# A change to a kernel

A Trainium2 kernel in raw Bass. Each change is traced through the code before it is run; then its result is given, and at the end why.

## The inputs

The reference program's inputs, by name, type and shape:

~~~text
x: float32 [64, 64, 512]
itok_B_0_6: int32 [64]
L0_cond_W: float32 [512, 512]
L0_cond_A: float32 [8, 16, 512]
L0_cond_Bm: float32 [8, 512, 16]
L0_cond_scalings: float32 [8]
L0_ffn_Wsh_up: float32 [2, 512, 256]
L0_ffn_Wsh_down: float32 [2, 256, 512]
L0_ffn_Wrt_up: float32 [16, 512, 256]
L0_ffn_Wrt_down: float32 [16, 256, 512]
L0_ffn_W_router: float32 [512, 16]
~~~

## The kernel

This version passes the check below. Parts that the changes do not touch are left out, as marked.

~~~python
from contextlib import ExitStack
import concourse.bass as bass
from concourse import mybir
F32 = mybir.dt.float32
BF16 = mybir.dt.bfloat16
F16 = mybir.dt.float16
I32 = mybir.dt.int32
U32 = mybir.dt.uint32
ALU = mybir.AluOpType
ACT = mybir.ActivationFunctionType
AX_X = mybir.AxisListType.X
RMAX = bass.bass_isa.ReduceOp.max
P = 128
B, S, H = 64, 64, 512
TOK = B * S
HK = H // P
D = 256
DM = D // P
E_SH, E_RT = 2, 16
K_TOP = 2
# ... lines 21 to 23 left out
CHUNK = 256
NT = CHUNK // P
NB = CHUNK // S
NC = TOK // CHUNK
TT = TOK // P
EM = E_SH * DM
EARLY = 4
LATE = NC - EARLY
NJ = (TOK * K_TOP + E_RT * (P - 1)) // P
# ... lines 33 to 35 left out
WU, WD = HK * D, DM * H
UP_HI, UP_LO, DN_HI, DN_LO = 0, WU, 2 * WU, 2 * WU + WD
WE = 2 * (WU + WD)
SPLITS = 2 * (E_RT + 1)
A_HALF = NC // 2
SCALED = SH_UP, SH_DN, RT_UP, RT_DN, C_EARLY, C_ALL = range(6)
SH_FIRST, SH_REST, ROUTED = range(3)
# ... lines 43 to 47 left out
def adaln_moe_kernel(nc, xT, x_rows, idx, WT, AT, BmT, scal, sh_up, sh_dn, rt_w, w_r, out):
    ctx = ExitStack()
    with ctx:
        def sb(name, shape, dt=F32):
            return ctx.enter_context(nc.sbuf_tensor(name, shape, dt))
        def sem(name):
            return ctx.enter_context(nc.semaphore(name))
        def sems(name, n=2):
            return [sem(f"{name}{s}") for s in range(n)]
        xc_dram = nc.dram_tensor("xc_dram", [TOK, H], F32, kind="Internal").ap()
        xcT_dram = nc.dram_tensor("xcT_dram", [NC, P, HK * CHUNK], F32, kind="Internal").ap()
        s_dram = nc.dram_tensor("s_dram", [TOK, H], F32, kind="Internal").ap()
        r_dram = nc.dram_tensor("r_dram", [NJ * P, H], F32, kind="Internal").ap()
        shw = sb("shw", [P, E_SH, WE], F16)
        rtw = sb("rtw", [P, E_RT + 1, WE], F16)
# ... lines 63 to 65 left out
        condT_in = spare[:, 0:HK * CHUNK]
        xres = spare[:, HK * CHUNK:].rearrange("p (t h) -> p t h", t=NT)
        act_in = [sb(f"act_in{s}", [P, HK, CHUNK]) for s in range(2)]
        rows = [sb(f"rows{s}", [P, NT, H]) for s in range(2)]
        hid = [sb(f"hid{s}", [P, HK, CHUNK]) for s in range(2)]
        xam = [sb(f"xam{s}", [P, CHUNK]) for s in range(2)]
        actT = [v[:].rearrange("p k t -> p (k t)").bitcast(F16).rearrange("p (a k t) -> p a k t", a=2, k=HK) for v in act_in]
        hidT = [v[:].rearrange("p k t -> p (k t)").bitcast(F16).rearrange("p (a k t) -> p a k t", a=2, k=EM) for v in hid]
        tmp = sb("tmp", [P, EM * CHUNK])
# ... lines 75 to 77 left out
        def carve(sizes):
            at, views = 0, []
            for shape, dt in sizes:
                n = 1
                for d in shape:
                    n *= d
                words = n * (4 if dt is F32 else 2) // 4
                v = region[:, at:at + words]
                at += words
                if dt is not F32:
                    v = v.bitcast(dt)
                if len(shape) == 2:
                    v = v.rearrange("p (a b) -> p a b", a=shape[0])
                if len(shape) == 3:
                    v = v.rearrange("p (a b c) -> p a b c", a=shape[0], b=shape[1])
                views.append(v)
            assert at <= HK * H + HK * AR + H + HK * E_RT
            return views
        wt, at_, bmt, wr = carve([((HK, H), F32), ((HK, AR), F32), ((H,), F32), ((HK, E_RT), F32)])
        ex, acc0, acc1, pref, past = carve([((TT, E_RT + 1), F32), ((TT, E_RT), F32), ((TT, E_RT), F32),
                                            ((TT, E_RT), F32), ((NJ, E_RT), BF16)])
        inv_bufs = carve([((GRP, P), BF16), ((GRP, NJ), BF16), ((GRP, 2, NJ), BF16)] * 2)
# ... lines 100 to 106 stand in the diff
        iota_p = sb("iota_p", [P, P], BF16)
        iota_j = sb("iota_j", [P, NJ])
        iota_e = sb("iota_e", [P, E_RT])
        tile_no = sb("tile_no", [P, TT])
        part_i = sb("part_i", [P, 1], I32)
# ... lines 112 to 123 left out
        gate = sb("gate", [P, K_TOP, TT])
# ... lines 125 to 133 left out
        pos = sb("pos", [P, K_TOP, TT], I32)
# ... lines 135 to 143 left out
        c_chunk = sb("c_chunk", [P, NC])
        largest = sb("largest", [P, len(SCALED)])
        largest_all = sb("largest_all", [P, len(SCALED)])
        expo = sb("expo", [P, len(SCALED)], I32)
        neg_expo = sb("neg_expo", [P, len(SCALED)], I32)
        scale = sb("scale", [P, len(SCALED)], I32)
        unscale = sb("unscale", [P, len(SCALED)], I32)
        un_up, to_mid, un_dn = sb("un_up", [P, 3]), sb("to_mid", [P, 3]), sb("un_dn", [P, 3])
# ... lines 152 to 158 stand in the diff
        UP, DOWN = bank[1:3], bank[3:5]
        R_XT, R_UP, R_MT, R_DN = [bank[0], bank[5]], bank[6:8], bank[1:3], bank[3:5]
        w_cond, w_shared = sem("w_cond"), sem("w_shared")
        w_loaded = sems("w_loaded", 4)
# ... lines 163 to 171 stand in the diff
        act_loaded, act_used = sems("act_loaded"), sem("act_used")
        xa_ready, xam_ready = sem("xa_ready"), sem("xam_ready")
        cond_ready, rows_ready = sem("cond_ready"), sem("rows_ready")
        xpose_ready, condT_ready = sem("xpose_ready"), sem("condT_ready")
        rows_stored, condT_stored = sems("rows_stored"), sems("condT_stored")
        logit_ready, logit_copied, best_ready = sem("logit_ready"), sem("logit_copied"), sem("best_ready")
        place_found, top_ready = sem("place_found"), sem("top_ready")
        onehot_ready, prefix_ready = sem("onehot_ready"), sem("prefix_ready")
        shifted_ready, exp_ready = sem("shifted_ready"), sem("exp_ready")
        place_ready, place_used, sorted_ready = sem("place_ready"), sem("place_used"), sem("sorted_ready")
        up_ready, gelu_ready = sem("up_ready"), sem("gelu_ready")
        down_ready, shared_ready = sem("down_ready"), sem("shared_ready")
        x_loaded, sum_ready = sem("x_loaded"), sem("sum_ready")
        idx_first, idx_ready = sem("idx_first"), sem("idx_ready")
        xg_loaded = sems("xg_loaded")
        xgT_psum, xgT_ready = sem("xgT_psum"), sem("xgT_ready")
        r_up_ready, r_gelu_ready = sem("r_up_ready"), sem("r_gelu_ready")
# ... lines 189 to 197 stand in the diff
        def chunk_rows(dram, c):
            return dram[bass.ds(c * CHUNK, CHUNK), :].rearrange("(t p) h -> p t h", p=P)
        def chunk_T(dram, c):
# ... lines 201 to 224 stand in the diff
                sp.dma_start(dst, src).then_inc(w_cond, 16)
            sp.dma_start(sc_col[:], scal).then_inc(w_cond, 16)
            sp.dma_start(idx_b[:], idx.partition_broadcast(P)).then_inc(w_cond, 16)
            for c in range(2):
                sp.dma_start(flat(act_in[c][:]), chunk_T(xT, c)).then_inc(act_loaded[c], 16)
# ... lines 230 to 233 left out
            def cond_chunk(i, s, more):
                c = 2 * i + s
                if more:
                    sp.wait_ge(act_used, c + 1)
                    sp.dma_start(flat(act_in[s][:]), chunk_T(xT, c + 2)).then_inc(act_loaded[s], 16)
                sp.wait_ge(rows_ready, NT * c + NT)
                sp.dma_start(chunk_rows(xc_dram, c), rows[s][:]).then_inc(rows_stored[s], 16)
                sp.wait_ge(condT_ready, NT * c + NT)
                sp.dma_start(chunk_T(xcT_dram, c), flat(hid[s][:])).then_inc(condT_stored[s], 16)
            with sp.Fori(0, E_RT // 4 - 1) as i:
                for s in range(2):
                    cond_chunk(i, s, True)
                    sp.wait_ge(w_split, 2)
                    for r in (2 * s, 2 * s + 1):
                        n = 4 * i + r
                        sp.wait_ge(lot_max_ready, n + 1)
                        sp.dma_start(arrived(n + 5), rt_w[:, bass.ds(n + 4, 1), :].rearrange("p a n -> p (a n)")).then_inc(w_loaded[r], 16)
# ... lines 251 to 317 stand in the diff
                nc.gpsimd.iota(dst, [[1, n]], base=0, channel_multiplier=0,
                               allow_small_or_imprecise_dtypes=True).then_inc(iotas, 1)
            nc.gpsimd.iota(part_i[:], [[0, 1]], base=0, channel_multiplier=1).then_inc(iotas, 1)
# ... lines 321 to 332 left out
            def reduce_max(n, a, b):
                pool.wait_ge(largest_ready, n)
                nc.gpsimd.partition_all_reduce(largest_all[:, a:b], largest[:, a:b], P, RMAX).then_inc(reduced, 1)
            reduce_max(1, SH_UP, RT_UP)
            reduce_max(2, RT_UP, C_ALL)
            def add_x(i, s):
                c = 2 * i + s
# ... lines 340 to 356 stand in the diff
            def gather(i, s, first):
                j = 2 * i + s
                copied = idx_first if first else idx_ready
                if not first:
                    pool.wait_ge(xgT_psum, j - 1)
                nc.gpsimd.tensor_copy(slot_idx[s][:], tok[:, bass.ds(j, 1)]).then_inc(copied, 1)
                pool.wait_ge(sorted_ready, 1)
                pool.wait_ge(copied, j + 1 if first else j - 1)
                nc.gpsimd.indirect_dma_start(
                    out=xg[s], out_offset=None, in_=xc_dram,
                    in_offset=bass.IndirectOffsetOnAxis(ap=slot_idx[s][:].bitcast(U32), axis=0),
# ... lines 368 to 402 stand in the diff
                nc.scalar.activation(dst, src, ACT.Copy, scale=col(scale, n).bitcast(F32)).then_inc(w_half, 1)
            def high_routed(e):
                act.wait_ge(w_split, 2 * e + 1)
# ... lines 406 to 415 stand in the diff
                    act.wait_ge(rows_stored[s], 16 * i)
                    act.wait_ge(c_chunk_ready, c - 1)
# ... lines 418 to 472 stand in the diff
            def r_high(j, s):
                act.wait_ge(xgT_psum, j + 1)
                nc.scalar.activation(xgT[s][:, 0], R_XT[s][:].rearrange("p (k t) -> p k t", k=HK), ACT.Copy,
                                     scale=col(scale, C_ALL).bitcast(F32)).then_inc(xgT_half, 1)
            def r_rows(j, i, s, first=False):
                if not first:
                    act.wait_ge(rrow_stored[s], 16 * i)
                act.wait_ge(r_dn_ready, j + 1)
                nc.scalar.activation(rrow[s], R_DN[s][:], ACT.Copy, scale=col(un_dn, ROUTED)).then_inc(rrow_ready, 1)
# ... lines 482 to 494 left out
                r_gelu(2 * i + 2, 0)
                r_high(2 * i + 3, 1)
                r_rows(2 * i + 1, i, 1)
# ... lines 498 to 515 stand in the diff
            def link(ins):
                steps[0] += 1
# ... lines 518 to 525 left out
            def mask_xa(c, s):
                dve.wait_ge(xa_ready, c + 1)
                nc.vector.tensor_tensor(
                    xam[s][:].rearrange("p (b t) -> p b t", b=NB), XA[:, 0:CHUNK].rearrange("p (b t) -> p b t", b=NB),
                    mask[:, bass.ds(c * NB, NB)].unsqueeze(2).to_broadcast([P, NB, S]), ALU.mult,
                ).then_inc(xam_ready, 1)
            def cond_T(c, i, s, first=False):
                if not first:
                    dve.wait_ge(condT_stored[s], 16 * i)
                for t in range(NT):
                    dve.wait_ge(xpose_ready, NT * c + t + 1)
                    nc.vector.tensor_copy(hid[s][:, :, t * P:(t + 1) * P],
                                          XPOSE[t][:].rearrange("p (k t) -> p k t", k=HK)).then_inc(condT_ready, 1)
            def top(c, s):
                dve.wait_ge(logit_ready, c + 1)
                nc.vector.tensor_copy(lg_c[s][:], LOGIT[:, 0:NT * E_RT].rearrange("p (t e) -> p t e", t=NT)).then_inc(logit_copied, 1)
                dve.wait_ge(logit_copied, c + 1)
                nc.vector.tensor_copy(lg[:, bass.ds(c * NT, NT), :], lg_c[s][:])
                for t in range(NT):
                    nc.vector.max(best_c[s][:, t, :], lg_c[s][:, t, :]).then_inc(best_ready, 1)
                dve.wait_ge(best_ready, c * NT + NT)
                nc.vector.tensor_copy(best[:, bass.ds(c * NT, NT), :], best_c[s][:, :, 0:K_TOP])
                for t in range(NT):
                    nc.vector.max_index(best_i_c[s][:, t, :], best_c[s][:, t, :], lg_c[s][:, t, :]).then_inc(place_found, 1)
                dve.wait_ge(place_found, c * NT + NT)
                nc.vector.tensor_copy(chosen[:, :, bass.ds(c * NT, NT)],
                                      best_i_c[s][:, :, 0:K_TOP].rearrange("p t r -> p r t")).then_inc(top_ready, 1)
            def row_max(c, s):
# ... lines 554 to 560 stand in the diff
                    nc.vector.tensor_reduce(lot_max[:, :, bass.ds(e, 1)].rearrange("p u a -> p (u a)"),
                                            arrived(e + 1).rearrange("p (u n) -> p u n", u=2), AX_X, ALU.max,
                                            apply_absolute_value=True).then_inc(lot_max_ready, 1)
            def scales(n, a, b):
                dve.wait_ge(reduced, n)
                link(nc.vector.tensor_scalar(expo[:, a:b], largest_all[:, a:b].bitcast(I32), 255 * EXP_ONE, None, ALU.bitwise_and))
                link(nc.vector.tensor_scalar(neg_expo[:, a:b], expo[:, a:b], float(30 * EXP_ONE), -1.0, ALU.max, ALU.mult))
                link(nc.vector.tensor_scalar(unscale[:, a:b], neg_expo[:, a:b], -1.0, float(-TOP * EXP_ONE), ALU.mult, ALU.add))
                nc.vector.tensor_scalar(scale[:, a:b], neg_expo[:, a:b], float((TOP + 2 * BIAS) * EXP_ONE), None,
                                        ALU.add).then_inc(scale_ready, 1)
            def result_scales(n, c, up, dn):
                link(nc.vector.tensor_tensor(col(un_up, n), col(unscale, c).bitcast(F32), col(unscale, up).bitcast(F32), ALU.mult))
                nc.vector.tensor_scalar(col(to_mid, n).bitcast(I32), col(un_up, n).bitcast(I32), -1.0,
                                        float((2 * BIAS - HEAD) * EXP_ONE), ALU.mult, ALU.add)
                nc.vector.scalar_tensor_tensor(col(un_dn, n), col(un_up, n), float(1 << HEAD), col(unscale, dn).bitcast(F32),
                                               ALU.mult, ALU.mult).then_inc(un_ready, 1)
            def low(dst, src, n, hi, half):
                dve.wait_ge(w_half, half)
                nc.vector.scalar_tensor_tensor(dst, src, col(scale, n).bitcast(F32), hi, ALU.mult, ALU.subtract).then_inc(w_split, 1)
            def low_routed(e):
                def part(at):
# ... lines 582 to 639 stand in the diff
                                    ALU.subtract).then_inc(shifted_ready, 1)
            for r in range(K_TOP):
# ... lines 642 to 652 stand in the diff
            link(nc.vector.tensor_tensor(gate[:, 1, :], gate[:, 0, :], ex[:, :, E_RT], ALU.mult))
            dve.wait_ge(prefix_ready, 1)
            link(nc.vector.tensor_copy(acc0, TOT[:].rearrange("p (t e) -> p t e", t=TT)))
            src, dst, d = acc0, acc1, 1
            while d < TT:
                nc.vector.tensor_copy(dst[:, 0:d, :], src[:, 0:d, :])
                link(nc.vector.tensor_tensor(dst[:, d:, :], src[:, d:, :], src[:, :TT - d, :], ALU.add))
                src, dst, d = dst, src, 2 * d
# ... lines 661 to 678 left out
            for r in range(K_TOP):
                link(nc.vector.tensor_tensor(acc0, oh[r][:], pref, ALU.mult))
                link(nc.vector.tensor_reduce(pos_f[:, r, :], acc0, AX_X, ALU.add))
            link(nc.vector.tensor_copy(pos[:], pos_f[:]))
            link(nc.vector.tensor_scalar(hi_i[:], pos[:], P.bit_length() - 1, None, ALU.logical_shift_right))
# ... lines 684 to 689 stand in the diff
                    dve.wait_ge(place_used, g - 1)
                nc.vector.tensor_tensor(in_part[s], iota_p[:].unsqueeze(1).to_broadcast([P, GRP, P]),
# ... lines 692 to 705 left out
            def split_midT(j, s):
                dve.wait_ge(midT_psum, j + 1)
                src = R_MT[s][:, 0:D].rearrange("p (m t) -> p m t", m=DM)
                nc.vector.tensor_scalar(midT[s][:, 0], src, col(to_mid, ROUTED), None, ALU.mult).then_inc(midT_half, 1)
                dve.wait_ge(midT_half, j + 1)
                nc.vector.scalar_tensor_tensor(midT[s][:, 1], src, col(to_mid, ROUTED), midT[s][:, 0],
                                               ALU.mult, ALU.subtract).then_inc(midT_ready, 1)
            low_xgT(0, 0)
            with dve.Fori(0, NJ // 2 - 1) as i:
                low_xgT(2 * i + 1, 1)
                split_midT(2 * i, 0)
                low_xgT(2 * i + 2, 0)
                split_midT(2 * i + 1, 1)
# ... lines 719 to 749 stand in the diff
            def cond_products(c, i, s, first=False):
                pe.wait_ge(act_loaded[s], 16 * (i + 1))
                if not first:
                    pe.wait_ge(xam_ready, c)
                for k in range(HK):
                    last = mm(XA[:, 0:CHUNK], at_[:, k, :], act_in[s][:, k, :], start=(k == 0), stop=(k == HK - 1))
                last.then_inc(xa_ready, 1)
                for t in range(NT):
                    if not first:
                        pe.wait_ge(rows_ready, NT * c - NT + t + 1)
                    for k in range(HK):
                        last = mm(COND[t][:], act_in[s][:, k, t * P:(t + 1) * P], wt[:, k, :], start=(k == 0), stop=False)
# ... lines 762 to 766 left out
            def cond_transposes(c, s, first=False):
                for t in range(NT):
# ... lines 769 to 771 left out
                    for k in range(HK):
                        last = nc.tensor.transpose(XPOSE[t][:, k * P:(k + 1) * P], rows[s][:, t, k * P:(k + 1) * P], ident[:])
                    last.then_inc(xpose_ready, 1)
            def router_products(c, s, first=False):
# ... lines 776 to 778 left out
                for t in range(NT):
                    for k in range(HK):
                        last = mm(LOGIT[:, t * E_RT:(t + 1) * E_RT], hid[s][:, k, t * P:(t + 1) * P], wr[:, k, :],
# ... lines 782 to 959 left out
~~~

## The check

Each version is built for the chip and then run in the instruction-level simulator with its race detector on. The run must end, and the outputs must be finite and agree with the reference within bounds. A version can fail by a data race, a semaphore race, a deadlock, NaN or inf, wrong values, a read of memory that it has not written, or a refusal by the build. The simulator fills memory that was never written with NaN and refuses most reads of bytes that still belong to an earlier tile. The race detector takes semaphore waits and drains, with what follows from them, as order. Queue order serves between TensorE's matmuls and transposes, except in the row-tile case below; on another engine it does not order a compute instruction's write after an earlier compute instruction's read, whatever the distance. It also counts as data races, when nothing orders them, two engines on one PSUM bank and 32-partition quadrant, reads included; two matmuls from different row tiles of one tiling mode into one bank and quadrant; and two Pool instructions in which different Q7 cores both read or both write the same 16 partitions, the cores being counted from each operand's start partition. A wait on an engine's compute instruction covers its earlier compute instructions. Most reads of SBUF or PSUM bytes last written under another tensor's name are refused, padding included.

## Change 1, to the kernel above

~~~diff
--- before.py
+++ after.py
@@ -100,7 +100,13 @@
         in_part, in_tile, in_val = inv_bufs[0::3], inv_bufs[1::3], inv_bufs[2::3]
         routed_bufs = carve([((H,), F32), ((2, HK, P), F16), ((H,), F32)] * 2)
         xg, xgT, rrow = routed_bufs[0::3], routed_bufs[1::3], routed_bufs[2::3]
-        c_s, c_r0, c_r1 = carve([((H,), F32)] * 6)[0::3], carve([((H,), F32)] * 6)[1::3], carve([((H,), F32)] * 6)[2::3]
+        late = rtw[:].rearrange("p e n -> p (e n)").bitcast(F32)
+        assert (NC + 3 * K_TOP) * NT * H <= E_RT * WE // 2
+        def sum_rows(c, n=1):
+            return late[:, bass.ds(c * NT * H, n * NT * H)].rearrange("p (t h) -> p t h", h=H)
+        def routed_row(slot, r, t):
+            at = ((NC + slot * K_TOP + r) * NT + t) * H
+            return late[:, at:at + H]
         ident = sb("ident", [P, P])
         lower = sb("lower", [P, P], BF16)
         ones = sb("ones", [P, P], BF16)
@@ -152,7 +158,7 @@
         def col(v, n):
             return v[:, n:n + 1]
         slot_idx = [sb(f"slot_idx{s}", [P, 1], I32) for s in range(2)]
-        row_idx = [sb(f"row_idx{s}", [P, K_TOP], I32) for s in range(2)]
+        row_idx = [sb(f"row_idx{s}", [P, K_TOP, NT], I32) for s in range(3)]
         bank = [ctx.enter_context(nc.psum_tensor(f"bank{i}", [P, 512], F32)) for i in range(8)]
         XA, COND, XPOSE, LOGIT = bank[0], bank[1:3], bank[3:5], bank[5]
         PRE, TOT, INV = bank[6], bank[7], bank[0]
@@ -163,9 +169,8 @@
         lot_max_ready, largest_ready, reduced, scale_ready, un_ready = (
             sem("lot_max_ready"), sem("largest_ready"), sem("reduced"), sem("scale_ready"), sem("un_ready"))
         w_half, w_split, c_chunk_ready = sem("w_half"), sem("w_split"), sem("c_chunk_ready")
-        condT_loaded, condT_scaled, condT_half, actT_ready = (
-            sem("condT_loaded"), sem("condT_scaled"), sem("condT_half"), sem("actT_ready"))
-        gelu_scaled, hid_half, hid_ready = sem("gelu_scaled"), sem("hid_half"), sem("hid_ready")
+        condT_loaded, condT_half, actT_ready = sem("condT_loaded"), sem("condT_half"), sem("actT_ready")
+        hid_half, hid_ready = sem("hid_half"), sem("hid_ready")
         xgT_half, midT_half = sem("xgT_half"), sem("midT_half")
         iotas, masks, consts = sem("iotas"), sem("masks"), sem("consts")
         v_step = sem("v_step")
@@ -189,9 +194,12 @@
         midT_psum, midT_ready = sem("midT_psum"), sem("midT_ready")
         r_dn_ready, rrow_ready = sem("r_dn_ready"), sem("rrow_ready")
         rrow_stored = sems("rrow_stored")
-        c_idx_first, c_idx_ready = sem("c_idx_first"), sem("c_idx_ready")
-        c_s_loaded, c_r_loaded = sems("c_s_loaded"), sems("c_r_loaded")
-        c_half, c_ready, c_stored = sem("c_half"), sem("c_ready"), sems("c_stored")
+        c_idx_first, c_idx_ready, e_idx_first, e_idx_ready = (
+            sem("c_idx_first"), sem("c_idx_ready"), sem("e_idx_first"), sem("e_idx_ready"))
+        y_loaded, e_loaded, c_r_loaded = sems("y_loaded"), sem("e_loaded"), sems("c_r_loaded", 3)
+        half_weighed, weighed, e_half_weighed, e_weighed = (
+            sem("half_weighed"), sem("weighed"), sem("e_half_weighed"), sem("e_weighed"))
+        out_stored, e_stored = sem("out_stored"), sem("e_stored")
         block = ctx.enter_context(nc.Block())
         def flat(ap):
             return ap.rearrange("p k t -> p (k t)")
@@ -201,24 +209,10 @@
             return dram[bass.ds(c, 1)].rearrange("a p n -> p (a n)")
         def tile_rows(dram, n):
             return dram[bass.ds(n * P, P), :]
-        def parts(eng, prog, hi, lo, src, half, n, done):
-            eng.tensor_copy(hi, src).then_inc(half, 1)
-            prog.wait_ge(half, n)
-            eng.tensor_tensor(lo, src, hi, ALU.subtract).then_inc(done, 1)
-        def condT_of(first):
+        def condT_of(first=False):
             return tmp[:] if first else condT_in
-        def split_condT(eng, prog, c, s, first=False):
-            prog.wait_ge(condT_scaled, c + 1)
-            if not first:
-                prog.wait_ge(up_ready, EM * c - EM)
-            parts(eng, prog, actT[s][:, 0], actT[s][:, 1], condT_of(isinstance(c, int) and c == 0).rearrange("p (k t) -> p k t", k=HK),
-                  condT_half, c + 1, actT_ready)
-        def split_hid(eng, prog, c, s, first=False):
-            prog.wait_ge(gelu_scaled, c + 1)
-            if not first:
-                prog.wait_ge(down_ready, NT * c - NT)
-            parts(eng, prog, hidT[s][:, 0], hidT[s][:, 1], tmp[:].rearrange("p (k t) -> p k t", k=EM),
-                  hid_half, c + 1, hid_ready)
+        def by_block(v):
+            return v.rearrange("p (k t) -> p k t", k=HK)
         @block.sync
         def _(sp):
             for dst, src in ((at_, AT), (wt, WT), (bmt, BmT), (wr, w_r)):
@@ -251,67 +245,68 @@
             with sp.Fori(E_RT // 4 - 1, A_HALF - 1) as i:
                 for s in range(2):
                     cond_chunk(i, s, True)
-            sp.wait_ge(condT_stored[0], 16)
-            sp.dma_start(condT_of(True), chunk_T(xcT_dram, 0)).then_inc(condT_loaded, 16)
-            for s in range(2):
-                cond_chunk(A_HALF - 1, s, False)
-            def load_condT(c):
-                sp.dma_start(condT_in, chunk_T(xcT_dram, c)).then_inc(condT_loaded, 16)
+            def load_condT(c, first=False):
+                sp.dma_start(condT_of(first), chunk_T(xcT_dram, c)).then_inc(condT_loaded, 16)
             def load_x(c):
                 sp.dma_start(xres, chunk_rows(x_rows, c)).then_inc(x_loaded, 16)
+            sp.wait_ge(condT_stored[0], 16)
+            load_condT(0, first=True)
+            cond_chunk(A_HALF - 1, 0, False)
             sp.wait_ge(w_split, SPLITS)
-            for s in range(2):
-                sp.wait_ge(condT_stored[s], 16 * A_HALF)
-            sp.wait_ge(condT_scaled, 1)
+            sp.wait_ge(condT_half, 1)
+            sp.wait_ge(condT_stored[1], 16)
             load_condT(1)
             load_x(0)
-            def shared_chunk(i, s, ahead=2):
-                c = 2 * i + s
-                if ahead == 2:
-                    sp.wait_ge(actT_ready, c + 2)
-                    load_condT(c + 2)
+            cond_chunk(A_HALF - 1, 1, False)
+            for s in range(2):
+                sp.wait_ge(condT_stored[s], 16 * A_HALF)
+            def next_condT(c):
+                sp.wait_ge(actT_ready, c + 2)
+                load_condT(c + 2)
+            next_condT(0)
+            for c in range(EARLY):
+                if c + 1 < EARLY:
+                    next_condT(c + 1)
                 sp.wait_ge(sum_ready, c + 1)
-                sp.dma_start(chunk_rows(s_dram, c), rows[s][:]).then_inc(rows_stored[s], 16)
-                if ahead:
+                sp.dma_start(chunk_rows(s_dram, c), rows[c % 2][:]).then_inc(rows_stored[c % 2], 16)
+                if c + 1 < EARLY:
                     load_x(c + 1)
-            for c in range(EARLY):
-                shared_chunk(c // 2, c % 2)
             with sp.Fori(0, NJ // 2) as i:
                 for s in range(2):
                     j = 2 * i + s
                     sp.wait_ge(rrow_ready, j + 1)
                     sp.dma_start(tile_rows(r_dram, j), rrow[s]).then_inc(rrow_stored[s], 16)
-            def sum_loads(k, first=False):
-                for s in range(2):
-                    n = 2 * k + s
-                    if not first:
-                        sp.wait_ge(c_stored[s], 16 * k)
-                    sp.dma_start(c_s[s], tile_rows(s_dram, n)).then_inc(c_s_loaded[s], 16)
-            def sum_stores(k):
-                for s in range(2):
-                    n = 2 * k + s
-                    sp.wait_ge(c_ready, n + 1)
-                    sp.dma_start(tile_rows(out, n), c_s[s]).then_inc(c_stored[s], 16)
-            def late_chunk(i, s, ahead=2, first=False):
-                k = 2 * i + s - EARLY
-                sp.wait_ge(rows_stored[s], 16 * (A_HALF + i - EARLY // 2 + 1))
-                sum_loads(k, first)
-                shared_chunk(i, s, ahead)
-                sum_stores(k)
-            sp.wait_ge(xgT_psum, NJ)
-            for s in range(2):
-                late_chunk(EARLY // 2, s, first=(s == 0))
+            def load_y(c, s):
+                sp.dma_start(sum_rows(c), chunk_rows(x_rows, c)).then_inc(y_loaded[s], 16)
+            def late_loads(i, s):
+                next_condT(2 * i + s)
+                sp.wait_ge(y_loaded[s], 16 * (i - EARLY // 2 + 1))
+                load_y(2 * i + s + 2, s)
+            def store_sums(i, s):
+                c = 2 * i + s
+                sp.wait_ge(shared_ready, NT * c + NT)
+                sp.dma_start(chunk_rows(out, c), sum_rows(c)).then_inc(out_stored, 16)
+            sp.wait_ge(r_dn_ready, NJ)
+            for s in range(2):
+                load_y(EARLY + s, s)
+            for s in range(2):
+                late_loads(EARLY // 2, s)
+            for s in range(2):
+                sp.wait_ge(rows_stored[s], 16 * (A_HALF + EARLY // 2))
+            sp.dma_start(sum_rows(0, EARLY), s_dram[0:EARLY * CHUNK, :].rearrange("(t p) h -> p t h", p=P)).then_inc(e_loaded, 16)
+            for s in range(2):
+                store_sums(EARLY // 2, s)
             with sp.Fori(EARLY // 2 + 1, A_HALF - 1) as i:
                 for s in range(2):
-                    late_chunk(i, s)
-            for s in range(2):
-                late_chunk(A_HALF - 1, s, 1 - s)
-            for k in range(LATE, NC):
-                sp.wait_ge(rows_stored[k % 2], 16 * (A_HALF + k // 2 + 1))
-                sum_loads(k)
-                sum_stores(k)
-            for s in range(2):
-                sp.wait_ge(c_stored[s], 16 * NC)
+                    late_loads(i, s)
+                    store_sums(i, s)
+                k = i - (EARLY // 2 + 1)
+                sp.wait_ge(e_weighed, k + 1)
+                sp.dma_start(chunk_rows(out, k), sum_rows(k)).then_inc(e_stored, 16)
+            for s in range(2):
+                store_sums(A_HALF - 1, s)
+            sp.wait_ge(out_stored, 16 * LATE)
+            sp.wait_ge(e_stored, 16 * EARLY)
         @block.gpsimd
         def _(pool):
             def iota(dst, n):
@@ -340,17 +335,22 @@
                 pool.wait_ge(shared_ready, NT * c + NT)
                 pool.wait_ge(x_loaded, 16 * (c + 1))
                 nc.gpsimd.tensor_tensor(rows[s][:], rows[s][:], xres, ALU.add).then_inc(sum_ready, 1)
-            for c in range(EARLY + 2):
-                if c < 2:
-                    pool.wait_ge(act_used, NC - 1 + c)
-                if c <= EARLY:
-                    split_condT(nc.gpsimd, pool, c, c % 2, first=c < 2)
-                if c == 1:
-                    reduce_max(3, C_ALL, C_ALL + 1)
-                if 1 <= c <= EARLY:
-                    split_hid(nc.gpsimd, pool, c - 1, (c - 1) % 2, first=c < 3)
-                if c >= 2:
-                    add_x((c - 2) // 2, c % 2)
+            def low_condT(c):
+                pool.wait_ge(condT_half, c + 1)
+                nc.gpsimd.tensor_tensor(actT[c % 2][:, 1], by_block(condT_of(c == 0)), actT[c % 2][:, 0],
+                                        ALU.subtract).then_inc(actT_ready, 1)
+            def low_hid(c):
+                pool.wait_ge(hid_half, c + 1)
+                nc.gpsimd.tensor_tensor(hidT[c % 2][:, 1], by_block(tmp[:]), hidT[c % 2][:, 0],
+                                        ALU.subtract).then_inc(hid_ready, 1)
+            low_condT(0)
+            low_condT(1)
+            reduce_max(3, C_ALL, C_ALL + 1)
+            for c in range(EARLY):
+                low_hid(c)
+                low_condT(c + 2)
+                if c:
+                    add_x((c - 1) // 2, (c - 1) % 2)
             pool.wait_ge(sorted_ready, 1)
             for s in range(2):
                 pool.wait_ge(rows_stored[s], 16 * A_HALF)
@@ -368,35 +368,38 @@
                 ).then_inc(xg_loaded[s], 16)
             for s in range(2):
                 gather(0, s, True)
+            add_x((EARLY - 1) // 2, (EARLY - 1) % 2)
             with pool.Fori(1, NJ // 2) as i:
                 for s in range(2):
                     gather(i, s, False)
-            def gather_back(k, first):
-                copied = c_idx_first if first else c_idx_ready
-                for s in range(2):
-                    n = 2 * k + s
-                    if not first:
-                        pool.wait_ge(c_ready, n - 1)
-                    nc.gpsimd.tensor_copy(row_idx[s][:], pos[:, :, bass.ds(n, 1)].rearrange("p r a -> p (r a)")).then_inc(copied, 1)
-                    pool.wait_ge(sorted_ready, 1)
-                    pool.wait_ge(copied, n + 1 if first else n - 1)
-                    for r, dst in enumerate((c_r0, c_r1)):
+            def gather_back(c, slot, copied, n):
+                nc.gpsimd.tensor_copy(row_idx[slot][:], pos[:, :, bass.ds(c * NT, NT)]).then_inc(copied, 1)
+                pool.wait_ge(sorted_ready, 1)
+                pool.wait_ge(copied, n)
+                for r in range(K_TOP):
+                    for t in range(NT):
                         nc.gpsimd.indirect_dma_start(
-                            out=dst[s], out_offset=None, in_=r_dram,
-                            in_offset=bass.IndirectOffsetOnAxis(ap=row_idx[s][:, r:r + 1].bitcast(U32), axis=0),
-                        ).then_inc(c_r_loaded[s], 16)
-            pool.wait_ge(r_up_ready, NJ)
+                            out=routed_row(slot, r, t), out_offset=None, in_=r_dram,
+                            in_offset=bass.IndirectOffsetOnAxis(ap=row_idx[slot][:, r, t:t + 1].bitcast(U32), axis=0),
+                        ).then_inc(c_r_loaded[slot], 16)
+            def gather_late(c, s):
+                pool.wait_ge(weighed, c - EARLY - 1)
+                gather_back(c, s, c_idx_ready, c - EARLY - 1)
+            def gather_early(k):
+                pool.wait_ge(e_weighed, k)
+                gather_back(k, 2, e_idx_ready, k)
+            pool.wait_ge(r_dn_ready, NJ)
             for s in range(2):
                 pool.wait_ge(rrow_stored[s], 16 * (NJ // 2))
             for s in range(2):
-                gather_back(s, s == 0)
-                add_x(EARLY // 2, s)
-            with pool.Fori(EARLY // 2 + 1, A_HALF) as i:
-                for s in range(2):
-                    gather_back(2 * i + s - EARLY, False)
-                    add_x(i, s)
-            for k in range(LATE, NC):
-                gather_back(k, False)
+                gather_back(EARLY + s, s, c_idx_first, s + 1)
+            gather_back(0, 2, e_idx_first, 1)
+            with pool.Fori(EARLY // 2 + 1, A_HALF - 2) as i:
+                for s in range(2):
+                    gather_late(2 * i + s, s)
+                gather_early(i - EARLY // 2)
+            for c in range(NC - 4, NC):
+                gather_late(c, c % 2)
         @block.scalar
         def _(act):
             def high(dst, src, n):
@@ -406,10 +409,17 @@
                 high(rtw[:, bass.ds(e, 1), UP_HI:UP_HI + WU].rearrange("p a n -> p (a n)"), arrived(e + 1)[:, 0:WU], RT_UP)
                 act.wait_ge(w_split, 2 * e + 2)
                 high(rtw[:, bass.ds(e, 1), DN_HI:DN_HI + WD].rearrange("p a n -> p (a n)"), arrived(e + 1)[:, WU:], RT_DN)
-            def scale_condT(c, n=C_ALL):
+            def high_condT(c, s, n=C_ALL, early=False):
                 act.wait_ge(condT_loaded, 16 * (c + 1))
-                v = condT_of(isinstance(c, int) and c == 0)
-                nc.scalar.activation(v, v, ACT.Copy, scale=col(scale, n).bitcast(F32)).then_inc(condT_scaled, 1)
+                if early and c < 2:
+                    act.wait_ge(act_used, NC - 1 + c)
+                else:
+                    act.wait_ge(up_ready, EM * c - EM)
+                src, by = condT_of(early and c == 0), col(scale, n).bitcast(F32)
+                last = nc.scalar.activation(actT[s][:, 0], by_block(src), ACT.Copy, scale=by)
+                if early:
+                    last = nc.scalar.activation(src, src, ACT.Copy, scale=by)
+                last.then_inc(condT_half, 1)
             def cond_rows(i, s, first=False):
                 c = 2 * i + s
                 if not first:
@@ -418,55 +428,64 @@
                 for t in range(NT):
                     act.wait_ge(cond_ready, NT * c + t + 1)
                     nc.scalar.copy(rows[s][:, t, :], COND[t][:]).then_inc(rows_ready, 1)
-            cond_rows(0, 0, first=True)
-            cond_rows(0, 1, first=True)
+            for s in range(2):
+                cond_rows(0, s, first=True)
             act.wait_ge(scale_ready, 1)
             high(shw[:, :, UP_HI:UP_HI + WU], arrived(0).rearrange("p (e n) -> p e n", e=E_SH), SH_UP)
             high(shw[:, :, DN_HI:DN_HI + WD], spare.rearrange("p (e n) -> p e n", e=E_SH), SH_DN)
-            cond_rows(1, 0)
             with act.Fori(1, A_HALF // 2) as i:
-                cond_rows(i, 1)
-                cond_rows(i + 1, 0)
+                for s in range(2):
+                    cond_rows(i, s)
             act.wait_ge(scale_ready, 2)
             with act.Fori(A_HALF // 2, A_HALF - 1) as i:
-                cond_rows(i, 1)
+                for s in range(2):
+                    for n in range(2):
+                        high_routed(4 * i - NC + 2 * s + n)
+                    cond_rows(i, s)
+            for s in range(2):
                 for n in range(2):
-                    high_routed(4 * i - NC + n)
-                cond_rows(i + 1, 0)
-                for n in range(2):
-                    high_routed(4 * i - NC + 2 + n)
-            scale_condT(0, C_EARLY)
-            cond_rows(A_HALF - 1, 1)
-            for n in range(4):
-                high_routed(E_RT - 4 + n)
+                    high_routed(E_RT - 4 + 2 * s + n)
+                if s:
+                    high_condT(0, 0, C_EARLY, early=True)
+                cond_rows(A_HALF - 1, s)
             act.wait_ge(shifted_ready, 1)
             nc.scalar.activation(ex, ex, ACT.Exp).then_inc(exp_ready, 1)
-            def gelus(c, n=SH_REST, first=False):
-                if not first:
+            def gelus(c, s, n=SH_REST, early=False):
+                if early and c == 0:
+                    act.wait_ge(actT_ready, 1)
+                else:
                     act.wait_ge(hid_ready, c)
                 for em in range(EM):
                     act.wait_ge(up_ready, EM * c + em + 1)
                     nc.scalar.activation(tmp[:, em * CHUNK:(em + 1) * CHUNK], UP[em % 2][:, 0:CHUNK], ACT.Gelu,
                                          scale=col(un_up, n)).then_inc(gelu_ready, 1)
+                if early and c < 2:
+                    act.wait_ge(condT_stored[s], 16 * A_HALF)
+                else:
+                    act.wait_ge(down_ready, NT * c - NT)
                 act.wait_ge(gelu_ready, EM * c + EM)
-                nc.scalar.activation(tmp[:], tmp[:], ACT.Copy, scale=col(to_mid, n)).then_inc(gelu_scaled, 1)
-            def shared_rows(i, s, n=SH_REST):
-                c = 2 * i + s
+                last = nc.scalar.activation(hidT[s][:, 0], by_block(tmp[:]), ACT.Copy, scale=col(to_mid, n))
+                if early:
+                    last = nc.scalar.activation(tmp[:], tmp[:], ACT.Copy, scale=col(to_mid, n))
+                last.then_inc(hid_half, 1)
+            def shared_rows(c):
+                i, s, n = c // 2, c % 2, SH_FIRST
                 act.wait_ge(rows_stored[s], 16 * (A_HALF + i))
                 for t in range(NT):
                     act.wait_ge(down_ready, NT * c + t + 1)
                     nc.scalar.activation(rows[s][:, t, :], DOWN[t][:], ACT.Copy, scale=col(un_dn, n)).then_inc(shared_ready, 1)
             act.wait_ge(un_ready, 1)
-            scale_condT(1, C_EARLY)
-            act.wait_ge(actT_ready, 1)
-            gelus(0, SH_FIRST, first=True)
-            for c in range(1, EARLY):
-                if c + 1 == EARLY:
-                    act.wait_ge(un_ready, 3)
-                scale_condT(c + 1, C_EARLY if c + 1 < EARLY else C_ALL)
-                gelus(c, SH_FIRST)
-                shared_rows((c - 1) // 2, (c - 1) % 2, SH_FIRST)
-            shared_rows((EARLY - 1) // 2, (EARLY - 1) % 2, SH_FIRST)
+            high_condT(1, 1, C_EARLY, early=True)
+            act.wait_ge(c_chunk_ready, NC)
+            for c in range(EARLY):
+                gelus(c, c % 2, SH_FIRST, early=True)
+                if c + 2 == EARLY:
+                    act.wait_ge(scale_ready, 3)
+                high_condT(c + 2, c % 2, C_EARLY if c + 2 < EARLY else C_ALL, early=True)
+                if c:
+                    shared_rows(c - 1)
+            shared_rows(EARLY - 1)
+            act.wait_ge(un_ready, 3)
             def r_gelu(j, s):
                 act.wait_ge(r_up_ready, j + 1)
                 nc.scalar.activation(mid[s], R_UP[s][:, 0:D], ACT.Gelu, scale=col(un_up, ROUTED)).then_inc(r_gelu_ready, 1)
@@ -498,18 +517,16 @@
             r_gelu(NJ - 1, 1)
             r_rows(NJ - 2, NJ // 2 - 1, 0)
             r_rows(NJ - 1, NJ // 2 - 1, 1)
-            scale_condT(EARLY + 1)
-            gelus(EARLY)
-            with act.Fori(EARLY // 2, A_HALF - 1) as i:
-                scale_condT(2 * i + 2)
-                gelus(2 * i + 1)
-                shared_rows(i, 0)
-                scale_condT(2 * i + 3)
-                gelus(2 * i + 2)
-                shared_rows(i, 1)
-            gelus(NC - 1)
-            shared_rows(A_HALF - 1, 0)
-            shared_rows(A_HALF - 1, 1)
+            def late_step(c, s):
+                high_condT(c + 2, s)
+                gelus(c + 1, 1 - s)
+            gelus(EARLY, 0)
+            for s in range(2):
+                late_step(EARLY + s, s)
+            with act.Fori(EARLY // 2 + 1, A_HALF - 1) as i:
+                for s in range(2):
+                    late_step(2 * i + s, s)
+            gelus(NC - 1, 1)
         @block.vector
         def _(dve):
             steps = [0]
@@ -554,7 +571,7 @@
                 dve.wait_ge(rows_ready, NT * c + NT)
                 nc.vector.tensor_reduce(c_chunk[:, bass.ds(c, 1)], rows[s][:].rearrange("p t h -> p (t h)"), AX_X, ALU.max,
                                         apply_absolute_value=True).then_inc(c_chunk_ready, 1)
-            def lot_maxima(c, i, s):
+            def lot_maxima(i, s):
                 for r in (2 * s, 2 * s + 1):
                     e = 4 * i + r
                     dve.wait_ge(w_loaded[r], 16 * (i + 1))
@@ -582,58 +599,44 @@
                     return rtw[:, bass.ds(e, 1), at:at + WU].rearrange("p a n -> p (a n)")
                 low(part(UP_LO), arrived(e + 1)[:, 0:WU], RT_UP, part(UP_HI), 2 * e + 3)
                 low(part(DN_LO), arrived(e + 1)[:, WU:], RT_DN, part(DN_HI), 2 * e + 4)
+            def end_chunk(c, i, s, first=False):
+                cond_T(c, i, s, first)
+                top(c, s)
+                row_max(c, s)
+            def search_step(i, s, first=False):
+                mask_xa(2 * i + s, s)
+                lot_maxima(i, s)
+                end_chunk(2 * i + s - 1, i - 1 + s, 1 - s, first)
             mask_xa(0, 0)
             dve.wait_ge(w_shared, 2 * 16)
             nc.vector.tensor_reduce(col(largest, SH_UP), arrived(0), AX_X, ALU.max, apply_absolute_value=True)
             nc.vector.tensor_reduce(col(largest, SH_DN), spare, AX_X, ALU.max,
                                     apply_absolute_value=True).then_inc(largest_ready, 1)
-            mask_xa(1, 1)
-            cond_T(0, 0, 0, first=True)
-            top(0, 0)
-            row_max(0, 0)
+            lot_maxima(0, 0)
+            search_step(0, 1, first=True)
             scales(1, SH_UP, RT_UP)
             low(shw[:, :, UP_LO:UP_LO + WU], arrived(0).rearrange("p (e n) -> p e n", e=E_SH), SH_UP, shw[:, :, UP_HI:UP_HI + WU], 1)
             low(shw[:, :, DN_LO:DN_LO + WD], spare.rearrange("p (e n) -> p e n", e=E_SH), SH_DN, shw[:, :, DN_HI:DN_HI + WD], 2)
-            lot_maxima(0, 0, 0)
-            mask_xa(2, 0)
-            cond_T(1, 0, 1, first=True)
-            top(1, 1)
-            row_max(1, 1)
-            lot_maxima(1, 0, 1)
-            with dve.Fori(1, A_HALF // 2) as i:
-                for s in range(2):
-                    c = 2 * i + s
-                    mask_xa(c + 1, 1 - s)
-                    cond_T(c, i, s)
-                    top(c, s)
-                    row_max(c, s)
-                    lot_maxima(c, i, s)
-            dve.wait_ge(c_chunk_ready, A_HALF)
+            search_step(1, 0, first=True)
+            search_step(1, 1)
+            with dve.Fori(2, A_HALF // 2) as i:
+                for s in range(2):
+                    search_step(i, s)
+            dve.wait_ge(c_chunk_ready, EARLY)
             dve.wait_ge(lot_max_ready, E_RT)
             nc.vector.tensor_reduce(largest[:, RT_UP:RT_DN + 1], lot_max[:], AX_X, ALU.max)
-            nc.vector.tensor_reduce(col(largest, C_EARLY), c_chunk[:, 0:A_HALF], AX_X, ALU.max).then_inc(largest_ready, 1)
+            nc.vector.tensor_reduce(col(largest, C_EARLY), c_chunk[:, 0:EARLY], AX_X, ALU.max).then_inc(largest_ready, 1)
             scales(2, RT_UP, C_ALL)
             result_scales(SH_FIRST, C_EARLY, SH_UP, SH_DN)
-            with dve.Fori(A_HALF // 2, A_HALF - 1) as i:
+            with dve.Fori(A_HALF // 2, A_HALF) as i:
                 for s in range(2):
                     c = 2 * i + s
-                    mask_xa(c + 1, 1 - s)
-                    cond_T(c, i, s)
-                    top(c, s)
-                    row_max(c, s)
+                    mask_xa(c, s)
                     for n in range(2):
                         low_routed(2 * c - NC + n)
-            mask_xa(NC - 1, 1)
-            cond_T(NC - 2, A_HALF - 1, 0)
-            top(NC - 2, 0)
-            row_max(NC - 2, 0)
-            for n in range(2):
-                low_routed(E_RT - 4 + n)
+                    end_chunk(c - 1, i - 1 + s, 1 - s)
             cond_T(NC - 1, A_HALF - 1, 1)
             top(NC - 1, 1)
-            row_max(NC - 1, 1)
-            dve.wait_ge(c_chunk_ready, NC)
-            nc.vector.tensor_reduce(col(largest, C_ALL), c_chunk[:], AX_X, ALU.max).then_inc(largest_ready, 1)
             dve.wait_ge(top_ready, NC)
             nc.vector.tensor_tensor(ex[:, :, 0:E_RT], lg[:], best[:, :, 0:1].to_broadcast([P, TT, E_RT]), ALU.subtract)
             nc.vector.tensor_tensor(ex[:, :, E_RT:E_RT + 1], best[:, :, 1:2], best[:, :, 0:1],
@@ -642,11 +645,9 @@
                 link(nc.vector.tensor_tensor(oh[r][:], iota_e[:].unsqueeze(1).to_broadcast([P, TT, E_RT]),
                                              chosen[:, r, :].unsqueeze(2).to_broadcast([P, TT, E_RT]), ALU.is_equal))
             nc.vector.tensor_tensor(oh_sum[:], oh[0][:], oh[1][:], ALU.add).then_inc(onehot_ready, 1)
-            for n in range(2, 4):
-                low_routed(E_RT - 4 + n)
-            scales(3, C_ALL, C_ALL + 1)
-            result_scales(SH_REST, C_ALL, SH_UP, SH_DN)
-            result_scales(ROUTED, C_ALL, RT_UP, RT_DN)
+            row_max(NC - 1, 1)
+            dve.wait_ge(c_chunk_ready, NC)
+            nc.vector.tensor_reduce(col(largest, C_ALL), c_chunk[:], AX_X, ALU.max).then_inc(largest_ready, 1)
             dve.wait_ge(exp_ready, 1)
             link(nc.vector.tensor_reduce(zsum[:], ex[:, :, 0:E_RT], AX_X, ALU.add))
             link(nc.vector.reciprocal(gate[:, 0, :], zsum[:]))
@@ -684,6 +685,9 @@
             link(nc.vector.tensor_scalar(lo_i[:], pos[:], P - 1, None, ALU.bitwise_and))
             link(nc.vector.tensor_copy(hi_f[:], hi_i[:]))
             link(nc.vector.tensor_copy(lo_f[:], lo_i[:]))
+            scales(3, C_ALL, C_ALL + 1)
+            result_scales(SH_REST, C_ALL, SH_UP, SH_DN)
+            result_scales(ROUTED, C_ALL, RT_UP, RT_DN)
             for g in range(NG):
                 s, r, n0 = g % 2, g % K_TOP, g // K_TOP * GRP
                 if g >= 2:
@@ -719,31 +723,59 @@
             low_xgT(NJ - 1, 1)
             split_midT(NJ - 2, 0)
             split_midT(NJ - 1, 1)
-            def sums(k):
-                for s in range(2):
-                    n = 2 * k + s
-                    dve.wait_ge(c_s_loaded[s], 16 * (k + 1))
-                    dve.wait_ge(c_r_loaded[s], K_TOP * 16 * (k + 1))
-                    nc.vector.scalar_tensor_tensor(c_s[s], c_r0[s], gate[:, 0, bass.ds(n, 1)], c_s[s],
-                                                   ALU.mult, ALU.add).then_inc(c_half, 1)
-                    dve.wait_ge(c_half, n + 1)
-                    nc.vector.scalar_tensor_tensor(c_s[s], c_r1[s], gate[:, 1, bass.ds(n, 1)], c_s[s],
-                                                   ALU.mult, ALU.add).then_inc(c_ready, 1)
-            split_condT(nc.vector, dve, EARLY + 1, 1)
-            split_hid(nc.vector, dve, EARLY, 0)
-            sums(0)
-            with dve.Fori(EARLY // 2, A_HALF - 1) as i:
-                c = 2 * i + 1
-                split_condT(nc.vector, dve, c + 1, 0)
-                split_hid(nc.vector, dve, c, 1)
-                sums(c - EARLY)
-                split_condT(nc.vector, dve, c + 2, 1)
-                split_hid(nc.vector, dve, c + 1, 0)
-                sums(c + 1 - EARLY)
-            split_hid(nc.vector, dve, NC - 1, 1)
-            sums(LATE - 1)
-            with dve.Fori(LATE, NC) as k:
-                sums(k)
+            def low_condT(c, s):
+                dve.wait_ge(condT_half, c + 1)
+                nc.vector.scalar_tensor_tensor(actT[s][:, 1], by_block(condT_in), col(scale, C_ALL).bitcast(F32),
+                                               actT[s][:, 0], ALU.mult, ALU.subtract).then_inc(actT_ready, 1)
+            def low_hid(c, s):
+                dve.wait_ge(hid_half, c + 1)
+                nc.vector.scalar_tensor_tensor(hidT[s][:, 1], by_block(tmp[:]), col(to_mid, SH_REST),
+                                               hidT[s][:, 0], ALU.mult, ALU.subtract).then_inc(hid_ready, 1)
+            def weigh(c, slot, m, n, half, done):
+                dve.wait_ge(c_r_loaded[slot], K_TOP * NT * 16 * m)
+                for r, signal in enumerate((half, done)):
+                    if r:
+                        dve.wait_ge(half, NT * n)
+                    for t in range(NT):
+                        y = sum_rows(c)[:, t, :]
+                        last = nc.vector.scalar_tensor_tensor(y, routed_row(slot, r, t), gate[:, r, bass.ds(c * NT + t, 1)], y,
+                                                              ALU.mult, ALU.add)
+                        if not r:
+                            last.then_inc(half, 1)
+                last.then_inc(done, 1)
+            def weigh_late(i, s):
+                m = i - EARLY // 2 + 1
+                dve.wait_ge(y_loaded[s], 16 * m)
+                weigh(2 * i + s, s, m, 2 * i + s - EARLY + 1, half_weighed, weighed)
+            def add_shared(c):
+                dve.wait_ge(weighed, c - EARLY + 1)
+                for t in range(NT):
+                    dve.wait_ge(down_ready, NT * c + t + 1)
+                    y = sum_rows(c)[:, t, :]
+                    nc.vector.scalar_tensor_tensor(y, DOWN[t][:], col(un_dn, SH_REST), y, ALU.mult, ALU.add).then_inc(shared_ready, 1)
+            low_hid(EARLY, 0)
+            for s in range(2):
+                if s:
+                    add_shared(EARLY)
+                low_condT(EARLY + s + 2, s)
+                low_hid(EARLY + s + 1, 1 - s)
+                weigh_late(EARLY // 2, s)
+            dve.wait_ge(e_loaded, 16)
+            with dve.Fori(EARLY // 2 + 1, A_HALF - 1) as i:
+                for s in range(2):
+                    c = 2 * i + s
+                    add_shared(c - 1)
+                    low_condT(c + 2, s)
+                    low_hid(c + 1, 1 - s)
+                    weigh_late(i, s)
+                k = i - (EARLY // 2 + 1)
+                weigh(k, 2, k + 1, k + 1, e_half_weighed, e_weighed)
+            add_shared(NC - 3)
+            low_hid(NC - 1, 1)
+            weigh_late(A_HALF - 1, 0)
+            add_shared(NC - 2)
+            weigh_late(A_HALF - 1, 1)
+            add_shared(NC - 1)
         @block.tensor
         def _(pe):
             mm = nc.tensor.matmul
~~~

### Trace

**Step 1. The diff in order.**
- Carve: `c_s/c_r0/c_r1` go. `late` views `rtw` as F32, with `sum_rows` and `routed_row`.
- `row_idx` becomes three of `[P, K_TOP, NT]`.
- Semaphores: `condT_scaled`, `gelu_scaled`, `c_s_loaded`, `c_half`, `c_ready`, `c_stored` go. `y_loaded`, `e_loaded`, `half_weighed`, `weighed`, `e_*`, `out_stored` are new.
- Helpers `parts/split_*` go; `by_block` comes.
- SP: reordered tail of the cond phase, prefetch of condT, late sums loaded and stored in `late`.
- Pool: low halves only, a moved `add_x`, new gathers.
- ACT: `high_condT` and `gelus` write the high half themselves and, when `early`, also rescale the source in place.
- DVE: `search_step`/`end_chunk` order, `C_EARLY` over 4 chunks, late low halves, `weigh`, `add_shared`.

**Step 2. Does `late` fit and who owns it?** NC = 16, NT = 2, H = 512. Sums take 16·1024 words and routed rows 6·1024, in all 22528. `E_RT * WE // 2` = 16·4096/2 = 32768. The assert holds. The name stays `rtw`. The first load is behind `sp.wait_ge(r_dn_ready, NJ)` and Pool's gathers behind the same wait, so the expert weights have been read. Closed.

**Step 3. Does the new DVE search order still pair up?** `search_step(i, s)` has c = 2i+s and calls `end_chunk(c-1, i-1+s, 1-s)`. (0,1): mask 1, lots 2 and 3, end chunk 0. (1,0): mask 2, lots 4 and 5, end chunk 1 with first. (1,1): end chunk 2, waits `condT_stored[0]` 16. (3,1): mask 7, lots 14 and 15, end chunk 6. Lots 4(i+1)+r are sent by SP after `cond_chunk(2i+s)`, which needs `cond_T(2i+s)`; DVE wants them one step after that. For (1,0), SP also needs `w_split` 2, which DVE raises before that step. No cycle there.

**Step 4. Does ACT meet DVE in the split phase?** ACT does chunks 2 to 7, then waits `scale_ready` 2. DVE reaches `scales(2)` after end chunk 6, with `c_chunk_ready` 4 already met. Then for c = 8 DVE does mask 8, `low_routed(0)`, `low_routed(1)`, end 7; ACT does `high_routed(0)`, `(1)`, rows 8, where `c_chunk_ready` 7 has been met. Middle, c = 12: DVE needs high 8 and 9, which come after rows 11 on ACT; that needs `c_chunk_ready` 10, given by row_max(9) at c = 10. Last, c = 15: high 14 and 15 come after rows 14, needing `c_chunk_ready` 13, given by row_max(12) at c = 13. The pairs advance.

**Step 5. `high_condT(0, 0, C_EARLY, early=True)`.** Its load: SP leaves `cond_chunk` 13, waits `condT_stored[0]` 16 and loads chunk 0 into `tmp`. ACT waits `condT_loaded` 16 and `act_used` 15, so `act_in[0]` is no longer read by the cond products. Up to here the bytes are ready. Then:

`last = nc.scalar.activation(actT[s][:, 0], by_block(src), ACT.Copy, scale=by)`
`if early: last = nc.scalar.activation(src, src, ACT.Copy, scale=by)`

With c = 0, `src` is all of `tmp`, 1024 words per partition. The first instruction reads `tmp`. The second writes those same words. What stands between them? No `wait_ge`, no drain, and the first carries no `then_inc` at all; only `last.then_inc(condT_half, 1)` follows the second. The question is whether ACT's queue orders a write after the earlier read. The Trainium skill's PSUM page calls the ScalarE queue strict FIFO, but that concerns issue into the engine; its VectorE page reports that same-engine accesses without a semaphore are not fenced, with a ScalarE case among the measurements. The check says outright that queue order off TensorE does not order a write after an earlier read, whatever the distance. The removed form was one in-place activation with `condT_scaled`, then a read by Pool after the wait, so it had no such pair.

**Step 6. Could some later wait order the pair?** A wait after the second instruction covers both, but it comes too late to separate them. The waits before (`condT_loaded`, `act_used`) precede both. The pair stays unordered on every schedule.

**Step 7. The same pattern elsewhere.** `high_condT(1, 1, C_EARLY, early=True)` repeats it on `condT_in`. In `gelus(..., early=True)`, `act.wait_ge(gelu_ready, EM * c + EM)` covers the gelu writes, then one activation reads `tmp` into `hidT[s][:, 0]` and the next rewrites `tmp`, again with nothing between. That makes chunks 0 to 3 for the hidden half too. Late calls have `early=False` and one activation, so they are clean; DVE's `low_*` there applies the scale itself.

**Step 8. Pool's low halves.** `low_condT` waits `condT_half` c+1, signalled by the second activation, and a wait covers earlier ones on that engine, so both the high half and the scaled source are visible. `low_hid` is alike. ACT rewrites `tmp` in `gelus(c)` only after `hid_ready` c, or `actT_ready` 1 for c = 0. Closed.

**Step 9. Late sums.** `weigh`: two tile multiplies raise `half` by 1 each, then `dve.wait_ge(half, NT * n)` precedes the second pass. For c = 4, n = 1 gives 2; for c = 15, n = 12 gives 24. `c_r_loaded` wants 64·m per slot, from four DMAs of 16. `gather_late(c)` waits `weighed` c−5: for c = 6 that is 1, i.e. chunk 4 weighed, the same slot. `add_shared(c)` waits `weighed` c−3, so chunk 4 waits 1, reached by `weigh_late(2, 0)` before it. `e_stored` reaches 64 over i = 3..6. `out_stored` reaches 192 = 16·12. These agree.

**Step 10. Operands.** `DOWN` is read by DVE, with a single PSUM tensor input; Pool touches only SBUF. Shapes [P, 4, 256] match on both sides. PE's lines for the late chunks are left out and nothing is taken from them.

**Step 11. Weighing.** The orders, counts and space checked above hold. The unordered read and rewrite of `tmp` on ACT in the early path is certain on every schedule and comes first in `high_condT(0)`, before any output exists. The values would likely come out right, but the race detector should report the write of `tmp` against the preceding read. The forecast is a data race.

Verdict before the run: it fails with a data race (chance of passing: 7 in 100).

### Result

The version passed the check.

## Why change 1 passed

A near version deadlocked:

~~~text
DeadlockException: Deadlock detected!
simulate(): machine quiescent with 53 timeline(s) still parked — deadlock:
  core 0 I-1087: parked on SemWait { wait: SyncWait { sync_type: semaphore, id: 114, ant_name: Some("condT_loaded"), wait_mode: sem_ge_imm, wait_value: Some(64), wait_reg: None }, receive_overhead_ns: 4 }
  core 0 I-2123: parked on SemWait { wait: SyncWait { sync_type: semaphore, id: 148, ant_name: Some("place_used"), wait_mode: sem_ge_imm, wait_value: Some(1), wait_reg: None }, receive_overhead_ns: 7 }
[cut]
~~~

From that version to this one:

~~~diff
--- before.py
+++ after.py
@@ -264,6 +264,8 @@
                 sp.wait_ge(actT_ready, c + 2)
                 load_condT(c + 2)
+            next_condT(0)
             for c in range(EARLY):
-                next_condT(c)
+                if c + 1 < EARLY:
+                    next_condT(c + 1)
                 sp.wait_ge(sum_ready, c + 1)
                 sp.dma_start(chunk_rows(s_dram, c), rows[c % 2][:]).then_inc(rows_stored[c % 2], 16)
~~~

The easiest place to break was SP's early loop, where the next condT load meets the wait for a finished sum. ACT's turn c=1 runs `gelus`, `high_condT(3)`, then `shared_rows(0)`. Pool's turn c=1 runs `low_hid(1)`, `low_condT(3)`, then `add_x(0)`. So sum 0 cannot exist before chunk 3 is loaded.

In the near version, SP called `next_condT(1)` only after `sp.wait_ge(sum_ready, 1)`. SP waited for `add_x(0)`, Pool for `condT_half` 4, and ACT for load 3. The message names ACT's side: `condT_loaded` at 64 = 16·(3+1). The parked `place_used` wait is likely downstream.

Here `next_condT(0)` stands before the loop, and `next_condT(c + 1)` stands before the wait for `sum_ready` c+1. Load 3 needs only `actT_ready` 3, from `low_condT(2)` in Pool's turn 0. Load 5 is likewise issued before the wait for sum 2, and the guard stops there. These orders come from the code.

ACT's read of `tmp` followed by its in-place rewrite was not reported. The second instruction also reads the bytes that it writes, which may be why the detector is silent. No message states this.

The trace in hindsight. Steps 5 to 7 found an unordered pair that the run did not report, and step 11 built the forecast on it. Step 5 quoted `last = nc.scalar.activation(src, src, ACT.Copy, scale=by)` and found nothing between the two instructions. It ignored that this instruction also reads `src`, in the same pattern. It also leaned on a VectorE-page measurement of reads after writes. The stated check, taken literally, would still flag the pair, so text and run disagree here. The Trainium skill calls ScalarE's queue strict FIFO.

The larger omission is that no step visited SP's early loop. Step 8 closed Pool's low halves by their semaphores alone, without asking which SP wait precedes load c+2. Setting `next_condT(c + 1)` against `sp.wait_ge(sum_ready, c + 1)`, and `low_condT(c + 2)` against `add_x`, would have shown the tight order. The recounted numbers of steps 2, 3, 4 and 9 hold.

To carry over. When a pipeline's prefetch distance grows on the consuming engines, check that the loading queue issues that load before it waits for any result those engines produce only after consuming it. Before forecasting that the detector reports a same-engine rewrite after a read, note whether the rewriting instruction itself reads those bytes in the same pattern; one run here passed such a pair, though nothing orders it.
